# A change to a kernel

A Trainium2 kernel in Tile. Each change is traced through the code before it is run; then its result is given, and at the end why.

## The inputs

From the reference program:

~~~python
kernel_name = 'mk_perceiver_d2_seqx_r4_5ff850'
~~~

The reference program's inputs, by name, type and shape:

~~~text
x: float32 [64, 32, 256]
ctx_1024: float32 [64, 257, 256]
mask_BxSxS2_ik1: int32 [64, 32, 257]
L0_xattn_wq: float32 [256, 256]
L0_xattn_wk: float32 [256, 256]
L0_xattn_wv: float32 [256, 256]
L0_xattn_w_out: float32 [256, 256]
L0_attn_W1: float32 [256, 1536]
L0_attn_b1: float32 [1536]
L0_attn_W2: float32 [512, 256]
L0_attn_b2: float32 [256]
L0_attn_init_h: float32 [512]
L0_ffn_Wg: float32 [256, 8]
L0_ffn_W1: float32 [8, 256, 1024]
L0_ffn_b1: float32 [8, 1024]
L0_ffn_W2: float32 [8, 1024, 256]
L0_ffn_b2: float32 [8, 256]
L0_ffn_Ws1: float32 [256, 1024]
L0_ffn_bs1: float32 [1024]
L0_ffn_Ws2: float32 [1024, 256]
L0_ffn_bs2: float32 [256]
L1_xattn_wq: float32 [256, 256]
L1_xattn_bq: float32 [256]
L1_xattn_wk: float32 [256, 256]
L1_xattn_bk: float32 [256]
L1_xattn_wv: float32 [256, 256]
L1_xattn_bv: float32 [256]
L1_attn_Wq: float32 [256, 256]
L1_attn_bq: float32 [256]
L1_attn_Wk: float32 [256, 256]
L1_attn_bk: float32 [256]
L1_attn_Wv: float32 [256, 256]
L1_attn_bv: float32 [256]
L1_ffn_gate_w: float32 [16, 256]
L1_ffn_gate_bias: float32 [16]
L1_ffn_w1: float32 [16, 192, 256]
L1_ffn_w2: float32 [16, 256, 192]
L1_ffn_w3: float32 [16, 192, 256]
L1_ffn_ws1: float32 [192, 256]
L1_ffn_ws2: float32 [256, 192]
L1_ffn_ws3: float32 [192, 256]
~~~

## The kernel

This version passes the check below. Parts that the changes do not touch are left out, as marked.

~~~python
from contextlib import ExitStack
from types import SimpleNamespace
import numpy as np
import concourse.bass as bass
import concourse.tile as tile
from concourse import mybir
F32 = mybir.dt.float32
F32R = mybir.dt.float32r
I32 = mybir.dt.int32
U32 = mybir.dt.uint32
AF = mybir.ActivationFunctionType
ALU = mybir.AluOpType
AX = mybir.AxisListType
P = 128
B, S, D, KEYS = 64, 32, 256, 257
T = B * S
NT = T // P
NB = T // 512
KP = 258
EPS = 1e-5
NONE = 4096
ROUND = 1.5 * 2 ** 23
LN2 = 0.693359375, -2.12194440e-4
def f(ap):
    return ap.bitcast(F32)
# ... lines 26 to 48 left out
COFF, CARR = _consts()
def _kt(w):
    k, n = w.shape
    return np.ascontiguousarray(w.reshape(k // P, P, n).transpose(1, 0, 2))
def layouts(i):
# ... lines 54 to 70 left out
    def ffn1(u1, u3, u2):
        u1, u3, u2 = u1.T, u3.T, u2.T
        up = _kt(np.concatenate([u1[:, :P], u3[:, :P], u1[:, P:], u3[:, P:]], 1))
        dn = np.zeros((P, 2, D), np.float32)
        dn[:, 0] = u2[:P]
        dn[64:, 1] = u2[P:]
        return np.concatenate([up.reshape(P, 768), dn.reshape(P, 512)], 1)
# ... lines 78 to 84 left out
    def ffn0(a, c):
        return np.stack([_kt(a).reshape(P, 2, 1024)[:, 0], _kt(a).reshape(P, 2, 1024)[:, 1],
                         _kt(c).reshape(P, 2, 1024)[:, 0], _kt(c).reshape(P, 2, 1024)[:, 1]], 0)
# ... lines 88 to 90 left out
    o["m0_b2"] = i["L0_ffn_b2"]
    o["m0_sw"] = ffn0(ws1, ws2)
    o["m0_sb1"] = np.ascontiguousarray(i["L0_ffn_bs1"].reshape(8, P).T)
    o["m0_sb2"] = i["L0_ffn_bs2"].reshape(1, D)
    o["gru_w1"] = _kt(i["L0_attn_W1"])
# ... lines 96 to 100 left out
def split(k, pool, src, shape, tag, eng_l=None, bufs=None):
    nc = k.nc
    h = pool.tile(shape, F32R, name=tag + "H", tag=tag + "H", bufs=bufs)
    l = pool.tile(shape, F32R, name=tag + "L", tag=tag + "L", bufs=bufs)
    nc.scalar.copy(h, src)
    (eng_l or nc.vector).tensor_tensor(l, src, f(h), ALU.subtract)
    return h, l
def mm3(nc, out, chunks):
    n = len(chunks)
    for c, (lh, ll, rh, rl) in enumerate(chunks):
        nc.tensor.matmul(out, lhsT=ll, rhs=rh, start=(c == 0), stop=False)
        nc.tensor.matmul(out, lhsT=lh, rhs=rl, start=False, stop=False)
        last = nc.tensor.matmul(out, lhsT=lh, rhs=rh, start=False, stop=(c == n - 1))
    return last
def consts(k, pool, first, last):
    lo, hi = COFF[first][0], sum(COFF[last])
    c = pool.tile([P, hi - lo], F32, name="c_" + first)
    k.nc.sync.dma_start(out=c, in_=k.a["consts"][:, lo:hi])
    for n, (o, w) in COFF.items():
        if lo <= o < hi:
            setattr(k, n, c[:, o - lo:o - lo + w])
def setup(tc, ctx, a):
    nc = tc.nc
    k = SimpleNamespace(nc=nc, tc=tc, a=a)
    k.cp = ctx.enter_context(tc.tile_pool(name="const", bufs=1))
    k.ps = ctx.enter_context(tc.tile_pool(name="ps", bufs=1, space=bass.MemoryType.PSUM))
    k.tags, k.banks = {}, {"mm": [7]}
    k.dram = ctx.enter_context(tc.tile_pool(name="dram", bufs=1, space=bass.MemoryType.DRAM))
    k.xp = ctx.enter_context(tc.tile_pool(name="xp", bufs=1))
    k.xnp = ctx.enter_context(tc.tile_pool(name="xnp", bufs=1))
    k.lnp = ctx.enter_context(tc.tile_pool(name="lnp", bufs=3))
    consts(k, k.cp, "ident", "b4")
    k.nhalf = k.cp.tile([P, 1], F32, name="nhalf")
# ... lines 134 to 136 left out
    for t in range(NT):
        k.x.append(k.xp.tile([P, D], F32, name=f"x{t}"))
# ... lines 139 to 143 left out
def load_x(k, n):
    for t in range(k.loaded, n):
        k.nc.sync.dma_start(out=k.x[t], in_=k.a["x"][bass.ts(t, P), :])
    k.loaded = max(n, k.loaded)
def after(k, later, earlier):
    k.tc.add_manual_dep(
        later.ins, earlier.ins.name,
        mybir.DependencyInfo(mybir.DependencyClass.NoSync, mybir.DependencyReason.DATA), reason="order")
def table(k, number):
    load = k.nc.scalar.add_instruction(mybir.InstLoadActFuncSet(
        name=k.nc.get_next_instruction_name(), engine=mybir.EngineType.Activation, act_func_set_id=number))
    for i in k.group[1:] if k.group else ():
        after(k, load, i)
    k.group = [load]
def act(k, *args, **kw):
    i = k.nc.scalar.activation(*args, **kw)
    after(k, i, k.group[0])
    k.group.append(i)
EXPLN, SIGMOID, SILU = 6, 2, 18
def begin(k, tags):
    k.banks, at = {}, 0
    for tag, n in dict([*tags.values(), ("mm", 8 - sum(dict(tags.values()).values()))]).items():
        k.banks[tag] = list(range(at, at + n))
        at += n
    k.tags = {name: tag for name, (tag, _) in tags.items()}
    k.xnT, k.nxt = k.nxt, {}
def psum(k, name):
    turn = k.banks[k.tags.get(name, "mm")]
    turn.append(turn.pop(0))
    return k.ps.tile([P, 512], F32, name=name, tag=f"bank{turn[-1]}")
def layernorm(k, tiles, mult=None, places=None):
# ... lines 175 to 177 left out
    mv = k.lnp.tile([P, n, 2], F32, name=f"ln_mv{n}")
    for i, t in enumerate(tiles):
        st = k.lnp.tile([P, 6], F32, name="ln_st")
        nc.vector.bn_stats(st, k.x[t])
        nc.vector.bn_aggr(mv[:, i, :], st)
    ve = k.lnp.tile([P, n], F32, name=f"ln_ve{n}")
    rs = k.lnp.tile([P, n], F32, name=f"ln_rs{n}")
    nc.vector.tensor_scalar(ve, mv[:, :, 1], EPS, None, ALU.add)
    if k.newton:
        ln = k.lnp.tile([P, n], F32, name=f"ln_ln{n}")
# ... lines 188 to 192 left out
        nc.vector.tensor_tensor(rs, rs, ve, ALU.mult)
    else:
        k.pow = nc.gpsimd.tensor_tensor(rs, ve, k.nhalf.to_broadcast([P, n]), ALU.pow)
    if mult is not None:
        rs2 = k.lnp.tile([P, 1], F32, name="ln_rs2")
# ... lines 198 to 200 left out
    for i, t in enumerate(tiles):
        xn = (places[i] if places else k.lnp.tile([P, D + 5], F32, name="ln_xn", bufs=4))[:, :D]
        nc.vector.tensor_scalar(xn, k.x[t], mv[:, i, 0:1], rs[:, i:i + 1], ALU.subtract, ALU.mult)
        out.append(xn)
    return out
def ln_T(k, tiles, mult=None, into=None, slots=(0, 1, 2, 3), places=None):
    into = k.nxt if into is None else into
    nc = k.nc
    tiles = [tiles] if isinstance(tiles, int) else tiles
    xns = layernorm(k, tiles, mult, places)
    for t, xn in zip(tiles, xns):
        tb, ti = divmod(t, 4)
        if ti == 0:
            pool = k.xnp if slots[tb] < 4 else k.xnp4
            into[tb] = tuple(pool.tile([P, 2, 512], F32R, name=f"xn{v}{slots[tb]}") for v in "HL")
        h, l = into[tb]
# ... lines 217 to 221 left out
def xattn0(k, tail=None, meanwhile=None):
    nc, tc, a = k.nc, k.tc, k.a
    with ExitStack() as es:
        begin(k, {"pk": ("A", 2), "pv": ("A", 2), "psc": ("B", 2), "ptp": ("C", 2), "pav": ("D", 1)})
        wp = es.enter_context(tc.tile_pool(name="x0w", bufs=1))
        pp = es.enter_context(tc.tile_pool(name="x0", bufs=3))
        vlast = wp.tile([P, B, 2], F32, name="vlast")
        ncl = wp.tile([P, 2, B], F32, name="nclT")
        def last_values(wv):
            cl = wp.tile([P, 2, B], F32, name="clT")
            nc.scalar.dma_start(out=cl, in_=a["clastT"])
            nc.gpsimd.tensor_scalar(ncl, cl, -1.0, None, ALU.mult)
            pv = psum(k, "pvl")[:, :2 * B].rearrange("p (e b) -> p e b", e=2)
            for e in range(2):
                for d in range(2):
                    nc.tensor.matmul(pv[:, e, :], lhsT=wv[:, d, bass.ts(e, P)], rhs=cl[:, d, :],
                                     start=(d == 0), stop=(d == 1))
            nc.vector.tensor_copy(vlast, pv.rearrange("p e b -> p b e"))
        w = []
        for j in (1, 2, 0, 3):
            raw = wp.tile([P, 2, D], F32, name="w_x0", bufs=2)
            nc.scalar.dma_start(out=raw, in_=a["w_x0"][:, j])
            w.append((raw, split(k, wp, raw, [P, 2, D], f"w_x0_{j}", nc.vector)))
            if j == 2:
                last_values(raw)
        (kH, kL), (vH, vL), (qH, qL), (oH, oL) = [v for _, v in w]
        mdram = k.dram.tile([T, KEYS], F32, name="mdram")
        def prep(t):
            mi = pp.tile([P, KEYS], I32, name="mi", bufs=1)
            nc.sync.dma_start(out=mi, in_=a["mask"][bass.ts(t, P), :])
            eq = pp.tile([P, KEYS], F32, name="meq", bufs=2)
            nc.vector.tensor_scalar(eq, mi, 1.0, None, ALU.is_equal)
            keep = pp.tile([P, 1], F32, name="keep")
# ... lines 255 to 261 left out
        def qproj(tb):
            h, l = k.xnT[tb]
            Q = (pp.tile([P, 2, 512], F32R, name="QH", bufs=2), pp.tile([P, 2, 512], F32R, name="QL", bufs=2))
            for e in range(2):
                es_ = bass.ts(e, P)
                ps = psum(k, "pq")
                mm3(nc, ps, [(qH[:, d, es_], qL[:, d, es_], h[:, d, :], l[:, d, :]) for d in range(2)])
                nc.scalar.mul(Q[0][:, e, :], ps, -0.25)
                nc.vector.scalar_tensor_tensor(Q[1][:, e, :], ps, -0.25, f(Q[0][:, e, :]), ALU.mult, ALU.subtract)
            return Q
        def project(b, Q):
            ct = pp.tile([P, 2, KP], F32, name="ct", bufs=2)
            k.ct = nc.sync.dma_start(out=ct, in_=a["ctxT"][b])
            if b % 4 == 0:
                mbt[b // 4] = pp.tile([P, 4, KEYS], F32, name="mb", bufs=2)
# ... lines 277 to 280 left out
            cH = pp.tile([P, 2, KP], F32R, name="cxH", bufs=2)
            cL = pp.tile([P, 2, KP], F32R, name="cxL", bufs=2)
            for d in range(2):
                nc.scalar.activation(cH[:, d, :], ct[:, d, :], AF.Identity, bias=ncl[:, d, b:b + 1])
                if d == 0:
                    nc.vector.scalar_tensor_tensor(cL[:, d, :], ct[:, d, :], ncl[:, d, b:b + 1], f(cH[:, d, :]),
                                                   ALU.add, ALU.subtract)
                else:
                    nc.gpsimd.tensor_scalar(ct[:, d, :], ct[:, d, :], ncl[:, d, b:b + 1], None, ALU.add)
                    nc.gpsimd.tensor_tensor(cL[:, d, :], ct[:, d, :], f(cH[:, d, :]), ALU.subtract)
            kT = (pp.tile([P, 2, KP], F32R, name="KH", bufs=3), pp.tile([P, 2, KP], F32R, name="KL", bufs=3))
# ... lines 292 to 297 left out
            v = pp.tile([P, 2, D], F32, name="V", bufs=4)
# ... lines 299 to 305 left out
            for part, nm in zip(Q, ("qbH", "qbL")):
                qt = pp.tile([P, 2, 8, S], F32R, name=nm, bufs=2)
                nc.gpsimd.tensor_tensor(
                    qt, f(part[:, :, qs]).unsqueeze(2).to_broadcast([P, 2, 8, S]),
                    k.hm.unsqueeze(1).unsqueeze(3).to_broadcast([P, 2, 8, S]), ALU.mult)
                qb.append(qt)
            return mb, kT, v, qb
        def score(mb, kT, qb):
            sm = pp.tile([P, 4, KEYS], F32, name="sm", bufs=3)
            pr = sm
            nm = pp.tile([P, 4], F32, name="nmax")
            su = pp.tile([P, 4], F32, name="ssum")
# ... lines 318 to 328 left out
            rs = pp.tile([P, 4], F32, name="rsum")
# ... lines 330 to 333 left out
        def weigh(b, pr, v, av):
            bi = b % 4
            pT = pp.tile([P, 2, 512], F32, name="pT", bufs=1)
            for kt in range(2):
# ... lines 338 to 340 left out
                if kt == 0:
                    nc.scalar.copy(pT[:, kt, :], ps)
                else:
                    nc.vector.tensor_copy(pT[:, kt, :], ps)
            for p in range(8):
# ... lines 346 to 349 left out
        def finish(t, av):
            av4 = av.rearrange("p b j (r q) -> p (b j) r q", r=2)
            o = pp.tile([P, 8, S], F32, name="oT", bufs=1)
            nc.vector.tensor_scalar(o, av4[:, :, 0, :], k.pm[:, 0:1], None, ALU.mult)
            nc.vector.scalar_tensor_tensor(o, av4[:, :, 1, :], k.pm[:, 1:2], o, ALU.mult, ALU.add)
            vl = vlast[:, bass.ts(t, 4), :].rearrange("p b j -> p (b j)")
            nc.gpsimd.tensor_tensor(o, o, vl.unsqueeze(2).to_broadcast([P, 8, S]), ALU.add)
            o = o.rearrange("p (b j) q -> p j b q", j=2)
            h = pp.tile([P, 2, 4, S], F32R, name="ooH", bufs=1)
            l = pp.tile([P, 2, 4, S], F32R, name="ooL", bufs=1)
            nc.scalar.copy(h, o)
            nc.vector.tensor_tensor(l, o, f(h), ALU.subtract)
            h, l = (v.rearrange("p j b q -> p j (b q)") for v in (h, l))
            ps = psum(k, "po")[:, :D]
            mm3(nc, ps, [(h[:, j, :], l[:, j, :], oH[:, j, :], oL[:, j, :]) for j in range(2)])
            nc.vector.tensor_tensor(k.x[t], k.x[t], ps, ALU.add)
            if tail:
                tail(t)
        st, av, Q, mbt = {}, {}, {}, {}
        FIRST, STEP, QAT = 2, 3, 14
# ... lines 370 to 397 left out
def gru_weights(k, wp):
    nc, a = k.nc, k.a
    w = SimpleNamespace(up=[], down=[])
    src = a["gru_w1"].rearrange("p d (m n) -> p d m n", n=P)
    for g in range(3):
        for d in range(2):
            raw = wp.tile([P, 4, P], F32, name="gwraw", bufs=2)
            nc.sync.dma_start(out=raw, in_=src[:, d, 4 * g:4 * g + 4, :])
            h, l = (wp.tile([P, 4, P], F32R, name=f"gw1_{g}{d}{v}") for v in "HL")
            nc.scalar.mul(h, raw, -1.0 if g else 1.0)
            if g:
                nc.vector.scalar_tensor_tensor(l, raw, -1.0, f(h), ALU.mult, ALU.subtract)
            else:
                nc.gpsimd.tensor_tensor(l, raw, f(h), ALU.subtract)
            w.up.append((h, l))
    for i in range(2):
        raw = wp.tile([P, 4, P], F32, name="gwraw", bufs=2).rearrange("p m n -> p (m n)").rearrange("p (j n) -> p j n", j=2)
        nc.sync.dma_start(out=raw, in_=a["gru_w2"][:, 2 * i:2 * i + 2, :])
        w.down.append(split(k, wp, raw, [P, 2, D], f"gw2_{i}", nc.gpsimd))
    w.b1 = wp.tile([P, 12], F32, name="gb1")
    nc.sync.dma_start(out=w.b1, in_=a["gru_b1"])
    w.b2 = wp.tile([P, D], F32, name="gb2")
    nc.sync.dma_start(out=w.b2, in_=a["gru_b2"].partition_broadcast(P))
    w.h0 = wp.tile([P, 4], F32, name="gh0")
    nc.sync.dma_start(out=w.h0, in_=a["gru_h0"])
    w.nb1 = wp.tile([P, 12], F32, name="gnb1")
    nc.vector.tensor_scalar(w.nb1, w.b1, -1.0, None, ALU.mult)
    w.hb1 = wp.tile([P, 4], F32, name="ghb1")
    nc.vector.tensor_scalar(w.hb1, w.b1[:, 0:4], 0.5, None, ALU.add)
    return w
def gru(k, w, tail=None):
    nc, tc, a = k.nc, k.tc, k.a
    with ExitStack() as es:
        begin(k, {"pf": ("A", 2), "pi": ("B", 2), "ph": ("C", 1), "py": ("D", 1), "plog": ("R", 1), "prank": ("R", 1)})
        pp = es.enter_context(tc.tile_pool(name="g", bufs=2))
        g0 = pp.tile([P, 4], F32, name="gg0", bufs=1)
        z = {}
        def proj(tb, m, name):
            h, l = k.xnT[tb]
            ps = psum(k, name)
            mm3(nc, ps, [(w.up[m // 4 * 2 + d][0][:, m % 4, :], w.up[m // 4 * 2 + d][1][:, m % 4, :], h[:, d, :], l[:, d, :])
                         for d in range(2)])
            return ps
        def gates(tb):
            for t in range(4 * tb, 4 * tb + 4):
                nc.gpsimd.tensor_tensor(k.x[t], k.x[t], w.b2, ALU.add)
            for j in range(4):
                ab = pp.tile([P, 2, 512], F32, name="gab")
# ... lines 446 to 450 left out
                ln = pp.tile([P, 2, 512], F32, name="gln")
# ... lines 452 to 455 left out
                z[tb, j] = pp.tile([P, 512], F32, name="gz", bufs=9)
                nc.gpsimd.tensor_tensor(z[tb, j], ln[:, 0, :], ln[:, 1, :], ALU.subtract)
        def recur(tb):
            hs = []
            for j in range(4):
                ph = proj(tb, j, "ph")
                av = pp.tile([P, 512], F32, name="ga")
                bv = pp.tile([P, 512], F32, name="gb")
                g = pp.tile([P, 512], F32, name="gg")
                zt = z.pop((tb, j))
                act(k, av, zt, AF.Sigmoid, scale=-1.0)
                act(k, bv, zt, AF.Sigmoid)
                act(k, g, ph, AF.Sigmoid, bias=w.b1[:, j:j + 1])
                nc.vector.scalar_tensor_tensor(g, ph, w.hb1[:, j:j + 1], g, ALU.add, ALU.max)
                nc.gpsimd.tensor_tensor(g, g, bv, ALU.mult)
# ... lines 471 to 474 left out
                h = pp.tile([P, 512], F32, name="gh")
                nc.vector.tensor_tensor_scan(h, av, g, 0.0, ALU.mult, ALU.add)
                hs.append(split(k, pp, h, [P, 512], "ghs", bufs=6))
            for ti in range(4):
                t = 4 * tb + ti
# ... lines 480 to 488 left out
        g0s = pp.tile([P, 4], F32, name="g0s", bufs=1)
        g0h = pp.tile([P, 4], F32, name="g0h", bufs=1)
# ... lines 491 to 500 left out
def width(K):
    return D + 2 * K + 1
def most(K, E):
    return K * T // 256 + E - 1
def clear(k, pool):
    k.slots = {E: k.dram.tile([most(K, E) * 256, width(K)], F32, name=f"slots{E}") for K, E in ((2, 8), (4, 16))}
    zero = pool.tile([P, width(4)], F32, name="r_zero")
    k.nc.gpsimd.memset(zero, 0.0)
    for to in k.slots.values():
        w = 2 * to.shape[1]
        to = to.rearrange("(p n) w -> p (n w)", p=P)
        for i in range(to.shape[1] // w):
            yield
            dma = k.nc.sync.dma_start(out=to[:, bass.ts(i, w)].rearrange("p (n w) -> p n w", n=2),
                                      in_=zero[:, :w // 2].unsqueeze(1).to_broadcast([P, 2, w // 2]))
            after(k, dma, k.ct)
class Router:
    def __init__(self, k, pool, K, E, gate):
        nc = k.nc
        self.k, self.pool, self.K, self.E, self.slots = k, pool, K, E, k.slots[E]
        self.W, self.NBLK = width(K), most(K, E)
        consts(k, pool, "before", "last")
        wg = pool.tile([P, 2, E], F32, name="r_g")
        nc.sync.dma_start(out=wg, in_=gate)
        self.g = split(k, pool, wg, [P, 2, E], "r_g")
        self.ex, self.first, self.off = (pool.tile([P, E], F32, name=f"r_{v}0") for v in ("ex", "first", "off"))
        self.total = pool.tile([P, 1], F32, name="r_total0")
        for v in (self.ex, self.first, self.off, self.total):
            nc.gpsimd.memset(v, 0.0)
        self.num = pool.tile([P, NT], I32, name="r_num")
        nc.vector.tensor_scalar(self.num, k.tok1, float(NONE - 1), None, ALU.add)
        self.past = pool.tile([P, NT, E], F32, name="r_past")
        nc.gpsimd.memset(self.past, 0.0)
        self.queue, self.done = [], []
    def send(self, n=None):
        for pos, row in self.queue[:n]:
            i = self.k.nc.gpsimd.indirect_dma_start(
                out=self.slots, out_offset=bass.IndirectOffsetOnAxis(ap=pos, axis=0), in_=row, in_offset=None)
            if not self.k.newton:
                after(self.k, i, self.k.pow)
            for o in self.done:
                self.k.tc.declare_no_dep(i.ins, o.ins, reason="every choice writes a place of its own")
            self.done.append(i)
        self.queue = self.queue[n:] if n else []
    def t(self, name, shape, dt=F32, bufs=2):
        return self.pool.tile(shape, dt, name="r_" + name, bufs=bufs)
# ... lines 547 to 562 left out
    def rows(self, n):
        if self.W == D + 5:
            self.row = [self.k.lnp.tile([P, self.W], F32, name="ln_xn", bufs=4) for _ in range(n)]
        else:
            self.row = [self.t("row", [P, self.W], bufs=6) for _ in range(n)]
        return self.row
    def logits(self, xT, tiles):
        nc = self.k.nc
        h, l = xT
        gH, gL = self.g
        ps = psum(self.k, "plog")[:, :len(tiles) * self.E].rearrange("p (t e) -> p t e", e=self.E)
        for i, t in enumerate(tiles):
            ts = bass.ts(t, P)
            self.asked = mm3(nc, ps[:, i, :], [(h[:, d, ts], l[:, d, ts], gH[:, d, :], gL[:, d, :]) for d in range(2)])
        return ps
    def place(self, g, val):
# ... lines 579 to 589 left out
        io = k.iota[:, :E].unsqueeze(1).to_broadcast([P, n * K, E])
        nc.vector.tensor_tensor(oh.rearrange("p k t e -> p (k t) e"),
                                xf.rearrange("p k t -> p (k t)").unsqueeze(2).to_broadcast([P, n * K, E]), io, ALU.is_equal)
        asg = self.t("asg", [P, n, E])
        nc.vector.tensor_reduce(asg, oh.rearrange("p k t e -> p t e k"), AX.X, ALU.add)
        for t in range(n):
            nc.gpsimd.tensor_copy(row[t][:, D + K:D + 2 * K], xf[:, :, t])
            nc.gpsimd.tensor_copy(row[t].bitcast(I32)[:, D + 2 * K:], self.num[:, g + t:g + t + 1])
        pr = psum(k, "prank")[:, :(n + 1) * E].rearrange("p (t e) -> p t e", e=E)
        nc.tensor.matmul(pr, lhsT=k.ident, rhs=self.ex.unsqueeze(1).to_broadcast([P, n + 1, E]), start=True, stop=False)
        nc.tensor.matmul(pr[:, 0:n], lhsT=k.before, rhs=asg, start=False, stop=False)
        for t in range(n):
            nc.tensor.matmul(pr[:, t + 1:], lhsT=k.ones, rhs=asg[:, t:t + 1, :].to_broadcast([P, n - t, E]),
                             start=False, stop=(t == n - 1))
        nb8 = self.t("nb8", [P, E, 8])
        nc.vector.tensor_tensor(nb8, pr[:, n, :].unsqueeze(2).to_broadcast([P, E, 8]),
                                k.mult.unsqueeze(1).to_broadcast([P, E, 8]), ALU.is_gt)
        first = self.t("first", [P, E])
        nc.vector.tensor_reduce(first, nb8, AX.X, ALU.add)
        new = self.t("new", [P, E])
        nc.vector.tensor_tensor(new, first, self.first, ALU.subtract)
        end = self.t("end", [P, E])
        nc.vector.tensor_tensor_scan(end, k.ones[:, :E], new, self.total, ALU.mult, ALU.add)
        off = self.t("off", [P, E])
        nc.vector.tensor_tensor(off, end, first, ALU.subtract)
        less = self.t("less", [P, E])
        nc.vector.tensor_tensor(less, self.off, off, ALU.subtract)
        flat = "p t e -> p (t e)"
        wide = lambda v: v.unsqueeze(1).to_broadcast([P, n, E])
        slot = self.t("slot", [P, n, E])
        nc.vector.scalar_tensor_tensor(slot, pr[:, 0:n], 1.0 / 256, wide(self.first), ALU.mult, ALU.is_lt)
        nc.vector.tensor_tensor(slot, slot, wide(less), ALU.mult)
        nc.vector.tensor_tensor(slot, slot, wide(off), ALU.add)
        nc.vector.scalar_tensor_tensor(slot, slot, 256.0, pr[:, 0:n], ALU.mult, ALU.add)
        pick = self.t("pick", [P, K, n, E])
        nc.vector.tensor_tensor(pick.rearrange("p k t e -> p k (t e)"), oh.rearrange("p k t e -> p k (t e)"),
                                slot.rearrange(flat).unsqueeze(1).to_broadcast([P, K, n * E]), ALU.mult)
        posf = self.t("posf", [P, K, n])
        nc.vector.tensor_reduce(posf, pick, AX.X, ALU.add)
        pos = self.t("pos", [P, K, n], I32)
        self.placed = nc.vector.tensor_copy(pos, posf)
        self.ex = self.t("ex", [P, E])
        nc.vector.tensor_copy(self.ex, pr[:, n])
        nc.vector.tensor_scalar(self.past[:, g // n, :], end, k.part, None, ALU.is_le)
        nc.vector.scalar_tensor_tensor(new, new, 1.0, less, ALU.min, ALU.mult)
        self.off2 = self.t("off2", [P, E])
        nc.vector.tensor_tensor(self.off2, self.off, new, ALU.subtract)
        self.first, self.off, self.total = first, self.off2, end[:, E - 1:E]
        if g == 0:
            self.early = self.experts(1)
        self.queue += [(pos[:, j, t:t + 1], row[t]) for t in range(n) for j in range(K)]
        return oh, mx
    def finish(self):
        k, E, N = self.k, self.E, self.NBLK
        nc = k.nc
        self.send()
        self.eb = self.experts(NT)
        self.used = self.t("used", [1, 1], I32, 1)
        nc.vector.tensor_copy(self.used, self.total[0:1])
        ebf = self.t("ebf", [P, 1], bufs=1)
        nc.vector.tensor_copy(ebf, self.eb)
        dg = self.t("ebd", [P, N], bufs=1)
        nc.vector.tensor_scalar(dg, k.ident[:, :N], ebf, None, ALU.mult)
        ps = psum(k, "prank")[:, :N]
        nc.tensor.matmul(ps, lhsT=k.ones, rhs=dg, start=True, stop=True)
        self.expert = self.t("expert", [P, N], bufs=1)
        self.known = nc.vector.tensor_copy(self.expert, ps)
    def experts(self, steps):
        nc = self.k.nc
        sm = self.t("ebs", [P, 1])
        nc.vector.tensor_reduce(sm, self.past[:, :steps, :].rearrange("p s e -> p (s e)"), AX.X, ALU.add)
        eb = self.t("eb", [P, 1], I32)
        nc.vector.tensor_copy(eb, sm)
        nc.vector.tensor_scalar(eb, eb, self.E - 1, None, ALU.bitwise_and)
        return eb
    def expert_of(self, blk):
        eb = self.early if blk < self.K else self.eb
        return self.k.nc.values_load(eb[blk:blk + 1, 0:1], engines=[mybir.EngineType.SP], min_val=0, max_val=self.E - 1)
    def rest(self, blk, make):
        used = self.k.nc.values_load(self.used[0:1, 0:1], min_val=0, max_val=self.NBLK)
        with self.k.tc.If(used > blk):
            make()
class Rows:
    def __init__(self, k, pool, r, *sums):
        self.k, self.pool, self.r, self.sums = k, pool, r, sums
    def load(self, u, blk):
        u.row = self.pool.tile([P, 2, self.r.W], F32, name="xg", bufs=3)
        self.k.nc.sync.dma_start(out=u.row, in_=self.r.slots[bass.ts(blk, 256), :].rearrange("(s p) w -> p s w", s=2))
    def turn(self, u, blk):
        k, r, K = self.k, self.r, self.r.K
        nc = k.nc
        pt = psum(k, "pxt").rearrange("p (d n) -> p d n", d=2)
        for s in range(2):
            for d in range(2):
                nc.tensor.transpose(pt[:, d, bass.ts(s, P)], u.row[:, s, bass.ts(d, P)], k.ident)
        u.x = split(k, self.pool, pt, [P, 2, 256], "xg")
        w = self.pool.tile([P, 2, K], F32, name="xgw", bufs=2)
        nc.vector.scalar_tensor_tensor(w, u.row[:, :, D + K:D + 2 * K], r.expert[:, blk:blk + 1], u.row[:, :, D:D + K],
                                       ALU.is_equal, ALU.mult)
        u.share = self.pool.tile([P, 2], F32, name="share", bufs=4)
        nc.vector.tensor_reduce(u.share, w, AX.X, ALU.add)
        u.to = self.pool.tile([P, 2], I32, name="to", bufs=5)
        nc.vector.tensor_scalar(u.to, u.row.bitcast(I32)[:, :, D + 2 * K], NONE, None, ALU.bitwise_xor)
    def add(self, u, blk, y):
        both = [self.k.nc.gpsimd.indirect_dma_start(
            out=self.sums[blk % len(self.sums)], out_offset=bass.IndirectOffsetOnAxis(ap=u.to[:, s:s + 1], axis=0),
            in_=y[:, s, :], in_offset=None, bounds_check=T - 1, oob_is_err=False, compute_op=ALU.add) for s in range(2)]
        self.k.tc.declare_no_dep(both[1].ins, both[0].ins, reason="an expert's slots hold different tokens")
class Lazy:
    def __init__(self, *makers):
        self.makers, self.made = makers, {}
    def __getitem__(self, i):
        if i not in self.made:
            self.made[i] = self.makers[i]()
        return self.made[i]
def moe0_router(k, pool):
    return Router(k, pool, 2, 8, k.a["m0_g"])
def moe0_route(k, r, g, n):
    nc = k.nc
    E, K = r.E, r.K
    lg = r.t("lg", [P, n, E + K])
    nc.vector.tensor_copy(lg[:, :, :E], r.logits(k.nxt[g // 4], range(g % 4, g % 4 + n)))
    _, mx = r.place(g, lg[:, :, :E])
    nc.vector.tensor_tensor(lg[:, :, E:], mx[:, :, :K], mx[:, :, 0:1].to_broadcast([P, n, K]), ALU.subtract)
    nc.vector.tensor_tensor(lg[:, :, :E], lg[:, :, :E], mx[:, :, 0:1].to_broadcast([P, n, E]), ALU.subtract)
    lg = r.exp(lg.rearrange("p t e -> p (t e)")).rearrange("p (t e) -> p t e", t=n)
    sm = r.t("sm", [P, n])
    nc.vector.tensor_reduce(sm, lg[:, :, :E], AX.X, ALU.add)
    nc.vector.reciprocal(sm, sm)
    top = r.t("top", [P, n, K])
    nc.vector.tensor_tensor(top, lg[:, :, E:], sm.unsqueeze(2).to_broadcast([P, n, K]), ALU.mult)
    nc.vector.tensor_tensor(sm, top[:, :, 0], top[:, :, 1], ALU.add)
    nc.vector.tensor_scalar(sm, sm, 1e-9, None, ALU.add)
    nc.vector.reciprocal(sm, sm)
    for t in range(n):
        nc.vector.tensor_scalar(r.row[t][:, D:D + K], top[:, t, :], sm[:, t:t + 1], None, ALU.mult)
def moe0(k, r, tail):
    nc, tc, a = k.nc, k.tc, k.a
    E, K, NBLK = r.E, r.K, r.NBLK
    with ExitStack() as es:
        begin(k, {"pxt": ("A", 1), "ph": ("B", 4), "py": ("C", 2)})
        wp = es.enter_context(tc.tile_pool(name="m0k", bufs=1))
        pp = es.enter_context(tc.tile_pool(name="m0", bufs=2))
        sums = k.dram.tile([T, D], F32, name="sums")
        rows = Rows(k, pp, r, sums)
        sb2 = wp.tile([P, D], F32, name="m0sb2")
        nc.sync.dma_start(out=sb2, in_=a["m0_sb2"].partition_broadcast(P))
        nc.vector.tensor_scalar(sb2, sb2, 0.1, None, ALU.mult)
        r.finish()
        table(k, SILU)
        def load(src, b1src, b2src=None):
            raw = []
            for c in range(4):
                w = pp.tile([P, 1024], F32, name="wraw", bufs=4)
                nc.sync.dma_start(out=w, in_=src(c))
                raw.append(w)
            b1 = pp.tile([P, 8], F32, name="b1", bufs=4)
            nc.sync.dma_start(out=b1, in_=b1src)
            b2 = None
            if b2src is not None:
                b2 = pp.tile([P, D], F32, name="b2", bufs=4)
                nc.sync.dma_start(out=b2, in_=b2src)
            hl = Lazy(*[lambda c=c: split(k, pp, raw[c], [P, 1024], "w", nc.gpsimd if c == 3 else nc.vector, 6)
                        for c in range(4)])
            return hl, b1, b2
        def up(u, fp):
            xH, xL = u.x
            hl, b1, _ = u.w
            ph = psum(k, "ph").rearrange("p (f n) -> p f n", f=2)
            hf = pp.tile([P, 2, 256], F32, name="hf")
            for q in range(2):
                f_ = 2 * fp + q
                mm3(nc, ph[:, q, :], [(hl[d][0][:, bass.ts(f_, P)], hl[d][1][:, bass.ts(f_, P)], xH[:, d, :], xL[:, d, :])
                                      for d in range(2)])
                act(k, hf[:, q, :], ph[:, q, :], AF.Silu, bias=b1[:, f_:f_ + 1])
            u.h.append(split(k, pp, hf, [P, 2, 256], "hs", bufs=8))
        def down(u, s):
            hl = u.w[0]
            if s == 0:
                u.y = psum(k, "py").rearrange("p (s d) -> p s d", s=2)
            ss = bass.ts(s, P)
            mm3(nc, u.y[:, s, :], [(u.h[f_ // 2][0][:, f_ % 2, ss], u.h[f_ // 2][1][:, f_ % 2, ss],
                                    hl[2 + f_ // 4][0][:, bass.ts(f_ % 4, D)], hl[2 + f_ // 4][1][:, bass.ts(f_ % 4, D)])
                                   for f_ in range(8)])
        def shared(u0, u1):
            w = []
            def start(u, n):
                if n == u0:
                    w.append(load(lambda c: a["m0_sw"][c], a["m0_sb1"]))
                u.w = w[0]
                h, l = k.xnT[n // 2]
                u.x = tuple(v[:, :, bass.ts(n % 2, 256)] for v in (h, l))
            def end(u, n):
                for s in range(2):
                    t = 2 * n + s
                    nc.vector.scalar_tensor_tensor(k.x[t], u.y[:, s, :], 0.1, k.x[t], ALU.mult, ALU.add)
                    if t < EARLY:
                        save(t)
            return [(n, start, lambda u, n: None, end) for n in range(u0, u1)]
        def experts(first, limit):
            def start(u, blk):
                e = r.expert_of(blk)
                es_ = bass.ds(e, 1)
                u.w = load(lambda c: a["m0_w"][es_, c].rearrange("e p n -> p (e n)"),
                           a["m0_b1"][es_].rearrange("e p n -> p (e n)"),
                           a["m0_b2"][es_].rearrange("e n -> (e n)").partition_broadcast(P))
                rows.load(u, blk)
            def end(u, blk):
                y = pp.tile([P, 2, D], F32, name="y")
                nc.vector.tensor_tensor(y, u.y, u.w[2].unsqueeze(1).to_broadcast([P, 2, D]), ALU.add)
                for s in range(2):
                    nc.gpsimd.tensor_scalar(y[:, s, :], y[:, s, :], u.share[:, s:s + 1], None, ALU.mult)
                rows.add(u, blk, y)
            return [(blk, start, rows.turn, end) for blk in range(first, limit)]
        def run(jobs):
            units = []
            def begin_unit(i):
                u = SimpleNamespace(h=[])
                units.append(u)
                jobs[i][1](u, jobs[i][0])
            begin_unit(0)
            for i in range(len(jobs) + 1):
                cur = units[i] if i < len(jobs) else None
                if i == 0:
                    jobs[0][2](cur, jobs[0][0])
                if i + 1 < len(jobs):
                    begin_unit(i + 1)
                if cur:
                    for fp in range(2):
                        up(cur, fp)
                        cur.w[0][2 + fp]
                if i:
                    prev = units[i - 1]
                    down(prev, 0)
                    down(prev, 1)
                    jobs[i - 1][3](prev, jobs[i - 1][0])
                if cur:
                    for fp in range(2, 4):
                        up(cur, fp)
                        if i + 1 < len(jobs):
                            units[i + 1].w[0][fp - 2]
                            if fp == 2:
                                jobs[i + 1][2](units[i + 1], jobs[i + 1][0])
        EARLY = 8
        def save(t):
            nc.sync.dma_start(out=sums[bass.ts(t, P), :], in_=k.x[t])
        for t in range(NT):
            nc.gpsimd.tensor_tensor(k.x[t], k.x[t], sb2, ALU.add)
        for t in range(EARLY, NT):
            save(t)
        run(shared(0, EARLY // 2) + experts(0, 19))
        r.rest(19, lambda: (run(experts(19, 20)), r.rest(20, lambda: run(experts(20, NBLK)))))
        for t in range(NT):
            nc.sync.dma_start(out=k.x[t], in_=sums[bass.ts(t, P), :])
        for t in range(EARLY):
            tail(t)
        run(shared(EARLY // 2, 8))
        for t in range(EARLY, NT):
            tail(t)
def attentions1(k, tail):
    nc, tc, a = k.nc, k.tc, k.a
    with ExitStack() as es:
        begin(k, {**{'pq': ('A', 2), 'psc': ('B', 1), 'ptp': ('C', 1), 'pav': ('D', 1), 'po': ('E', 1), 'pv': ('E', 1), 'plog': ('R', 1), 'prank': ('R', 1)}})
        mid = {}
        k.newton = True
        wp = es.enter_context(tc.tile_pool(name="l1w", bufs=1))
        pp = es.enter_context(tc.tile_pool(name="l1", bufs=2))
        table(k, EXPLN)
        def weights(name):
            w = wp.tile([P, 3, 2, D], F32, name="l1w")
            nc.sync.dma_start(out=w, in_=a[name + "_w"])
            b = wp.tile([P, 2, 2], F32, name=name + "b")
            nc.sync.dma_start(out=b, in_=a[name + "_b"])
            bv = wp.tile([P, D], F32, name=name + "bv")
            nc.sync.dma_start(out=bv, in_=a[name + "_bv"].partition_broadcast(P))
            return [split(k, wp, w[:, j], [P, 2, D], f"{name}w{j}") for j in range(3)], b, bv
        ((qH, qL), (kH, kL), (vH, vL)), xb, xbv = weights("x1")
        bk16 = wp.tile([P, 2], F32, name="x1bk")
        nc.vector.tensor_scalar(bk16, xb[:, 1, :], -1.0 / 16.0, None, ALU.mult)
        def queries(tb):
            h, l = k.xnT[tb]
            q = pp.tile([P, 2, 512], F32, name="q", bufs=1)
            for e in range(2):
                es_ = bass.ts(e, P)
                ps = psum(k, "pq")
                mm3(nc, ps, [(qH[:, d, es_], qL[:, d, es_], h[:, d, :], l[:, d, :]) for d in range(2)])
                nc.scalar.activation(q[:, e, :], ps, AF.Identity, bias=xb[:, 0, e:e + 1])
            gH, gL = split(k, pp, q, [P, 2, 512], "qs", bufs=1)
            c = pp.tile([P, 4], F32, name="qbk")
            ps = psum(k, "pq")[:, 0:4]
            for ti in range(4):
                for e in range(2):
                    nc.tensor.matmul(ps[:, ti:ti + 1], lhsT=q[:, e, bass.ts(ti, P)], rhs=bk16[:, e:e + 1],
                                     start=(e == 0), stop=(e == 1))
            nc.vector.tensor_copy(c, ps)
            qk = pp.tile([P, 2, 512], F32, name="qk")
            for d in range(2):
                ds_ = bass.ts(d, P)
                ps = psum(k, "pq")
                mm3(nc, ps, [(kH[:, e, ds_], kL[:, e, ds_], gH[:, e, :], gL[:, e, :]) for e in range(2)])
                nc.scalar.mul(qk[:, d, :], ps, -1.0 / 16.0)
            cl = pp.tile([4, 4, D], F32, name="x1cl")
            nc.sync.dma_start(out=cl, in_=a["clast"][:, bass.ts(tb, 4), :])
            return qk, c, cl
        def softmax(ps, bias, n):
            sc = pp.tile([P, n], F32, name=f"sc{n}")
            mn, su, rs = (pp.tile([P, 1], F32, name=f"s{v}{n}") for v in ("mn", "su", "rs"))
            nc.vector.tensor_tensor_reduce(out=sc, in0=ps, in1=bias, scale=1.0, scalar=3.0e38,
                                           op0=ALU.add, op1=ALU.min, accum_out=mn)
            act(k, sc, sc, AF.Exp, bias=mn, scale=-1.0, accum_out=su)
            nc.vector.reciprocal(rs, su)
            return sc, rs
        def xscore(t, qk, c, cl):
            ct, cn = [], []
            for hf in range(2):
                v = pp.tile([P, 2, 2, KP], F32, name="ct1", bufs=5)
                nc.sync.dma_start(out=v, in_=a["ctxT"][bass.ts(2 * t + hf, 2)].rearrange("b p d n -> p b d n"))
                ct.append(v)
            for hf in range(2):
                v = pp.tile([P, 2, 2, D], F32, name="cn1", bufs=5)
                nc.sync.dma_start(out=v, in_=a["ctxN"][t][:, bass.ts(hf, 2)])
                cn.append(v)
            ps = psum(k, "psc")[:, :KEYS]
            for d in range(2):
                for b in range(4):
                    nc.tensor.matmul(ps[bass.ts(b, S), :], lhsT=qk[:, d, bass.ds((t % 4) * P + b * S, S)],
                                     rhs=ct[b // 2][:, b % 2, d, :KEYS], start=(d == 0), stop=(d == 1))
            pr, rs = softmax(ps, c[:, t % 4:t % 4 + 1].to_broadcast([P, KEYS]), KEYS)
            return cn, pr, rs, cl
        def xweigh(t, cn, pr, rs, cl):
            pl = pp.tile([P, 4], F32, name="pl1")
            nc.vector.tensor_scalar(pl, k.b4, pr[:, KEYS - 1:KEYS], None, ALU.mult)
            ps = psum(k, "ptp")
            for kt in range(2):
                nc.tensor.transpose(ps[:, bass.ts(kt, P)], pr[:, bass.ts(kt, P)], k.ident)
            nc.tensor.transpose(ps[:4, 2 * P:3 * P], pl, k.ident)
            pT = pp.tile([P, 2, P], F32, name="pT1")
            nc.scalar.copy(pT, ps[:, :2 * P].rearrange("p (k n) -> p k n", k=2))
            plT = pp.tile([4, P], F32, name="plT1")
            nc.scalar.copy(plT, ps[:4, 2 * P:3 * P])
            av = psum(k, "pav")[:, :D]
            nc.tensor.matmul(av, lhsT=plT, rhs=cl[:, t % 4, :], start=True, stop=False)
            for kt in range(2):
                for b in range(4):
                    nc.tensor.matmul(av[bass.ts(b, S), :], lhsT=pT[:, kt, bass.ts(b, S)], rhs=cn[b // 2][:, b % 2, kt, :],
                                     start=False, stop=(kt == 1))
            o = pp.tile([P, D], F32, name="o1")
            nc.scalar.mul(o, av, rs)
            ps = psum(k, "ptp")[:, :D].rearrange("p (d n) -> p d n", d=2)
            for d in range(2):
                nc.tensor.transpose(ps[:, d, :], o[:, bass.ts(d, P)], k.ident)
            oH, oL = split(k, pp, ps, [P, 2, P], "os1")
            nc.gpsimd.tensor_tensor(k.x[t], k.x[t], xbv, ALU.add)
            ps = psum(k, "po")[:, :D]
            mm3(nc, ps, [(oH[:, d, :], oL[:, d, :], vH[:, d, :], vL[:, d, :]) for d in range(2)])
            nc.vector.tensor_tensor(k.x[t], k.x[t], ps, ALU.add)
            ln_T(k, t, into=mid, slots=(4, 0, 2, 0))
        def project(t):
            h, l = (v[:, :, bass.ds(t % 4 * P, 256)] for v in mid[t // 4])
            qk = pp.tile([P, 2, 2, 256], F32, name="qk1")
            for n in range(2):
                wH, wL = sw[n]
                for e in range(2):
                    es_ = bass.ts(e, P)
                    ps = psum(k, "pq")[:, :256]
                    mm3(nc, ps, [(wH[:, d, es_], wL[:, d, es_], h[:, d, :], l[:, d, :]) for d in range(2)])
                    nc.scalar.activation(qk[:, n, e, :], ps, AF.Identity, bias=(bq16 if n == 0 else sb[:, 1])[:, e:e + 1],
                                         scale=-1.0 / 16.0 if n == 0 else 1.0)
            return qk
        def sscore(t, qk):
            h, l = mid[t // 4]
            ts = bass.ts(t % 4, P)
            qs = bass.ts(t % 2, P)
            wH, wL = sw[2]
            pv = psum(k, "pv")[:, :D]
            mm3(nc, pv, [(h[:, d, ts], l[:, d, ts], wH[:, d, :], wL[:, d, :]) for d in range(2)])
            v = pp.tile([P, D], F32, name="v1")
            nc.scalar.copy(v, pv)
            ps = psum(k, "psc")[:, :P]
            for e in range(2):
                nc.tensor.matmul(ps, lhsT=qk[:, 0, e, qs], rhs=qk[:, 1, e, qs], start=(e == 0), stop=(e == 1))
            return v, *softmax(ps, k.causal, P)
        def sweigh(t, v, pr, rs):
            ps = psum(k, "ptp")[:, :P]
            nc.tensor.transpose(ps, pr, k.ident)
            pT = pp.tile([P, P], F32, name="pa1")
            nc.scalar.copy(pT, ps)
            av = psum(k, "pav")[:, :D]
            nc.tensor.matmul(av, lhsT=pT, rhs=v, start=True, stop=True)
            nc.gpsimd.tensor_tensor(k.x[t], k.x[t], sbv, ALU.add)
            nc.vector.scalar_tensor_tensor(k.x[t], av, rs, k.x[t], ALU.mult, ALU.add)
            tail(t)
        cross, own = {}, {}
        LAG = 4
        for i in range(NT + LAG + 1):
            if i < NT:
                if i == 0:
                    q = queries(0)
                if i % 4 == 0 and i:
                    q = qn
                cross[i] = xscore(i, *q)
                if i % 4 == 1 and i + 4 < NT:
                    qn = queries(i // 4 + 1)
            if i == 0:
                sw, sb, sbv = weights("a1")
                consts(k, wp, "causal", "causal")
                bq16 = wp.tile([P, 2], F32, name="a1bq")
# ... lines 997 to 1006 left out
def moe1_router(k, pool):
    r = Router(k, pool, 4, 16, k.a["m1_g"])
    r.gb = pool.tile([P, 16], F32, name="r_gb")
    k.nc.sync.dma_start(out=r.gb, in_=k.a["m1_gb"].partition_broadcast(P))
    return r
def moe1_route(k, r, g, n):
    nc = k.nc
    E, K, G = r.E, r.K, 4
# ... lines 1015 to 1058 left out
def moe1(k, r, out):
    nc, tc, a = k.nc, k.tc, k.a
    E, K, NBLK = r.E, r.K, r.NBLK
    with ExitStack() as es:
        EARLY = 8
        begin(k, {"plog": ("A", 2), "prank": ("A", 2), "pxt": ("A", 2), "ph": ("B", 4), "py": ("C", 2)})
        pp = es.enter_context(tc.tile_pool(name="m1", bufs=2))
        sums = k.dram.tile([T, D], F32, name="sums1")
# ... lines 1067 to 1070 left out
        def load(src):
            raw = pp.tile([P, 1280], F32, name="w1raw", bufs=4)
            nc.sync.dma_start(out=raw, in_=src)
            def half(lo, hi, nm):
                h, l = split(k, pp, raw[:, lo:hi], [P, hi - lo], "w1" + nm, bufs=3)
                return [v.rearrange("p (d n) -> p d n", d=2) for v in (h, l)]
            return Lazy(lambda: half(0, 768, "u"), lambda: half(768, 1280, "d"))
        def up(u):
            xH, xL = u.x
# ... lines 1080 to 1085 left out
            hf = pp.tile([P, 2, 256], F32, name="hf1", bufs=3)
# ... lines 1087 to 1090 left out
            hH = pp.tile([P, 2, 256], F32R, name="h1H", bufs=3)
            hL = pp.tile([P, 2, 256], F32R, name="h1L", bufs=3)
# ... lines 1093 to 1096 left out
        def down(u):
            hH, hL = u.h
            dH, dL = u.w[1]
            u.y = psum(k, "py").rearrange("p (s d) -> p s d", s=2)
            for s in range(2):
                ss = bass.ts(s, P)
                mm3(nc, u.y[:, s, :], [(hH[q, i, ss], hL[q, i, ss], dH[q, i, :], dL[q, i, :])
                                       for i, q in ((0, slice(0, P)), (1, slice(64, P)))])
        def shared(first, last):
            w = []
            def start(u, n):
                if n == first:
                    w.append(load(a["m1_sw"]))
                u.w = w[0]
                h, l = k.xnT[n // 2]
                u.x = tuple(v[:, :, bass.ts(n % 2, 256)] for v in (h, l))
            def end(u, n):
                y = pp.tile([P, 2, D], F32, name="y1", bufs=4)
                nc.scalar.copy(y, u.y)
                nc.sync.dma_start(out=sums[bass.ts(n, 256), :].rearrange("(s p) d -> p s d", s=2), in_=y)
            return [(n, start, lambda u, n: None, end) for n in range(first, last)]
        def experts(first, limit):
            def start(u, blk):
                if blk == 0:
                    with tc.high_priority():
                        r.finish()
                e = r.expert_of(blk)
                u.w = load(a["m1_w"][bass.ds(e, 1)].rearrange("e p n -> p (e n)"))
                rows.load(u, blk)
            def end(u, blk):
                y = pp.tile([P, 2, D], F32, name="y1", bufs=4)
                for s in range(2):
                    nc.scalar.mul(y[:, s, :], u.y[:, s, :], u.share[:, s:s + 1])
                rows.add(u, blk, y)
            return [(blk, start, rows.turn, end) for blk in range(first, limit)]
        def run(jobs):
            n = len(jobs)
            units = {}
            for i in range(n + 2):
                if i < n:
                    units[i] = SimpleNamespace()
                    jobs[i][1](units[i], jobs[i][0])
                if 1 <= i <= n:
                    u = units[i - 1]
                    jobs[i - 1][2](u, jobs[i - 1][0])
                    if n > USUAL:
                        with tc.issue_after((r.known if i > EARLY else turned).ins):
                            u.w[0], u.w[1]
                        with tc.issue_after(r.placed.ins), tc.issue_after(r.asked.ins):
                            up(u)
                    else:
                        u.w[0], u.w[1]
                        up(u)
                if i >= 2:
                    u = units.pop(i - 2)
                    down(u)
                    jobs[i - 2][3](u, jobs[i - 2][0])
        USUAL = 40
        run(shared(0, 8) + experts(0, USUAL))
        r.rest(40, lambda: (run(experts(40, 42)), r.rest(42, lambda: run(experts(42, NBLK)))))
        nc.gpsimd.dma_start(out=out, in_=sums, accum_op=ALU.add, max_dma_last_dim=2048)
AFTER_X0 = (1, 0, 2, 3)
def tail0(k, r, t):
    ln_T(k, [t, t + 1], slots=AFTER_X0, places=r.rows(2))
    r.send()
    moe0_route(k, r, t, 2)
def tail1(k, r, t, out):
    k.nc.sync.dma_start(out=out[bass.ts(t, P), :], in_=k.x[t])
    if t % 2 == 0:
        r.places = r.rows(2)
    ln_T(k, t, slots=(1, 3, 4, 2), places=[r.places[t % 2]])
    r.send(r.K)
    if t % 2 == 1:
        moe1_route(k, r, t - 1, 2)
def body(tc, a, out):
    with ExitStack() as es:
        k = setup(tc, es, a)
        with tc.tile_pool(name="m0r", bufs=1) as pool:
# ... lines 1175 to 1177 left out
            with tc.tile_pool(name="gw", bufs=1) as gp:
                w = []
                def meanwhile(i):
                    if i == 36:
                        w.append(gru_weights(k, gp))
                    if 4 <= i:
                        next(zeros, None)
                        if i % 4 == 0:
                            next(zeros, None)
                xattn0(k, lambda t: ln_T(k, t, slots=AFTER_X0), meanwhile)
                gru(k, w[0], lambda t: tail0(k, r, t))
            moe0(k, r, lambda t: ln_T(k, t))
        with tc.tile_pool(name="xnp4", bufs=1) as k.xnp4, tc.tile_pool(name="m1r", bufs=1) as pool:
            r = moe1_router(k, pool)
            attentions1(k, lambda t: tail1(k, r, t, out))
            moe1(k, r, out)
def kernel(**inputs):
    import concourse.bacc as bacc
    from concourse.bass_utils import run_bass_kernel_spmd
    arrays = {n + "_dram": np.ascontiguousarray(v) for n, v in layouts({n: np.asarray(v) for n, v in inputs.items()}).items()}
    nc = bacc.Bacc("TRN2", target_bir_lowering=False, num_devices=1)
    a = {n.removesuffix("_dram"): nc.dram_tensor(n, v.shape, mybir.dt.from_np(v.dtype), kind="ExternalInput").ap()
         for n, v in arrays.items()}
    out = nc.dram_tensor("out_dram", (T, D), F32, kind="ExternalOutput").ap()
    with tile.TileContext(nc, schedule_with_timeline_sim=True) as tc:
        body(tc, a, out)
    r = run_bass_kernel_spmd(nc, [arrays], core_ids=[0])
    return r.results[0]["out_dram"].reshape(B, S, D)
~~~

## The check

Each version is built for the chip and then run in the instruction-level simulator with its race detector on. The run must end, and the outputs must be finite and agree with the reference within bounds. A version can fail by a data race, a semaphore race, a deadlock, NaN or inf, wrong values, a read of memory that it has not written, or a refusal by the build. The simulator fills memory that was never written with NaN and refuses most reads of bytes that still belong to an earlier tile. Tile gives a tile its slot at its first write; tiles of one tag take their slots in the order in which the code first writes them, while other ready work may be reordered; a deadlock over slots is found when the kernel is built.

## Change 1, to the kernel above

~~~diff
--- before.py
+++ after.py
@@ -737,13 +737,13 @@
         nc.vector.tensor_scalar(sb2, sb2, 0.1, None, ALU.mult)
         r.finish()
         table(k, SILU)
-        def load(src, b1src, b2src=None):
+        def load(src, b1src, b2src=None, name="wraw"):
             raw = []
             for c in range(4):
-                w = pp.tile([P, 1024], F32, name="wraw", bufs=4)
+                w = pp.tile([P, 1024], F32, name=name, bufs=4)
                 nc.sync.dma_start(out=w, in_=src(c))
                 raw.append(w)
-            b1 = pp.tile([P, 8], F32, name="b1", bufs=4)
+            b1 = pp.tile([P, 8], F32, name="b1" + name, bufs=4)
             nc.sync.dma_start(out=b1, in_=b1src)
             b2 = None
             if b2src is not None:
@@ -772,11 +772,9 @@
                                     hl[2 + f_ // 4][0][:, bass.ts(f_ % 4, D)], hl[2 + f_ // 4][1][:, bass.ts(f_ % 4, D)])
                                    for f_ in range(8)])
         def shared(u0, u1):
-            w = []
+            w = load(lambda c: a["m0_sw"][c], a["m0_sb1"], name="wraw" if u0 == 0 else "wlate")
             def start(u, n):
-                if n == u0:
-                    w.append(load(lambda c: a["m0_sw"][c], a["m0_sb1"]))
-                u.w = w[0]
+                u.w = w
                 h, l = k.xnT[n // 2]
                 u.x = tuple(v[:, :, bass.ts(n % 2, 256)] for v in (h, l))
             def end(u, n):
@@ -838,12 +836,13 @@
         for t in range(EARLY, NT):
             save(t)
         run(shared(0, EARLY // 2) + experts(0, 19))
+        late = shared(EARLY // 2, 8)
         r.rest(19, lambda: (run(experts(19, 20)), r.rest(20, lambda: run(experts(20, NBLK)))))
         for t in range(NT):
             nc.sync.dma_start(out=k.x[t], in_=sums[bass.ts(t, P), :])
         for t in range(EARLY):
             tail(t)
-        run(shared(EARLY // 2, 8))
+        run(late)
         for t in range(EARLY, NT):
             tail(t)
 def attentions1(k, tail):
~~~

### Trace

1. Hunks in order.
 - `load` gains `name="wraw"`. The raw tiles `[P, 1024]` take that name with 4 slots, and the bias tile becomes `"b1" + name`, 4 slots of `[P, 8]`.
 - `shared` calls `load` when its job list is built. It uses `"wraw"` for `u0 == 0` and `"wlate"` otherwise, and `start` sets `u.w = w` with no list.
 - `late = shared(EARLY // 2, 8)` is placed after the first `run` and before `r.rest(19, ...)`.
 - `run(late)` replaces `run(shared(EARLY // 2, 8))`, at the same place as before.

2. Python values. `load` returns `(hl, b1, b2)`, so `w` is a tuple. `up` unpacks `hl, b1, _ = u.w`, `down` takes `u.w[0]`, and `run` uses `cur.w[0][2 + fp]`. All three fit a tuple of three with a `Lazy` first. The local `w` inside `load` is a separate scope. `src(c)` is evaluated at once, and the split lambdas bind `c=c`. `EARLY = 8` is assigned before either call of `shared`, so 4 and 8 are known.

3. First run, load order. Previously `begin_unit(0)` issued the load at n=0. Now `shared(0, 4)` issues it while the argument of `run` is built, and `experts(0, 19)` only builds a list. No instruction lies between the two points, so the wraw order is shared, block 0, block 1 and so on, as before.

4. Does a slot of "wraw" now wait on something later? For unit 3 (the last shared one), `begin_unit(4)` writes four wraw tiles for block 0. The shared raws were split in unit 0: `up` makes 0 and 1, and `cur.w[0][2 + fp]` makes 2 and 3. Their four slots are therefore free. At block 1, block 0's raws 0 and 1 were split at the end of unit 3 by `units[i + 1].w[0][fp - 2]`. Its raws 2 and 3 are split in unit 4 after block 1's loads appear in the code. Block 1's third and fourth loads need the slots of block 0's raws 2 and 3, whose splits need only "w" slots.

5. Can those "w" slots close a cycle? The tags are `wH` and `wL`, 6 slots each. Shared splits hold 4, and block 0's splits 0 and 1 take the other 2. Block 0's splits 2 and 3 take shared's slots 0 and 1, last read by unit 3's `up` at fp=3. Those reads come earlier and need no load of block 1. Unit 3's `down` reads shared halves 2 and 3, reused only by block 1's splits 0 and 1 at the end of unit 4, after `down(prev, 1)`. No wait goes backward.

6. The late load. After block 18 the code writes four "wlate" tiles and one "b1wlate". Each is the first use of its tag, with 4 fresh slots for 4 tiles and one of 4 for the bias. Can the sync-queue DMA block on a slot? No: no earlier tile has these tags, so the blocks inside the `If` cannot be waiting for them or holding them.

7. Who uses them across the conditionals? With the branch taken or not, wlate keeps its bytes. The old code loaded the raws after the branches. The new one writes them before and reads them after, both outside the `If`. The tiles in `k.xnT[2..3]` and `k.x` also live across it. Tile tracks each tile's accesses and emits the waits, so the split reads follow the full DMA completion. The Trainium skill's DMA page asks for that completion semaphore, and nothing here bypasses it.

8. Are any splits made early or inside a branch? `Lazy.__getitem__` runs only from `up`, `down` or `run`. For `late` the first call is `up(cur, 0)` in `run(late)`, outside the `If`. `made` is therefore filled on the unconditional path. Middle and last trips: unit n=5 and unit n=7 reuse the cached four pairs and create none. The w slots follow the old order: splits 0, 1, 2, 3 after the last expert block.

9. Bias lifetimes. The late `b1` is read by every `act(... bias=b1[:, f_:f_ + 1])` for n=4..7 and no later tile takes its tag. For the experts, `b1wraw` has the 4 slots that `b1` had. The first shared bias ends with unit 3; block 3's bias is the fifth tile and takes that slot, so it waits only for older reads. `b2` is None for shared, so tag `b2` is untouched.

10. Space in bytes per partition, pool m0. wraw is 4·4096 = 16384 and wlate 16384. wH and wL are 2·6·4096 = 49152. b2 is 4096, hf 4096, hsH and hsL 2·8·2048 = 32768, and y 4096. xg is 3·2112 = 6336, xgH and xgL 8192, and the two biases with xgw, share and to about 608. The sum is 142112. Adding sb2 1024, xp 16·1024 = 16384, xnp 8·4096 = 32768 and ln_xn 4·1056 = 4224 gives 196512.

11. The limit is 224 − 16, about 208 KiB, as the Trainium skill's SBUF page gives it for trn2. That leaves about 16,300 for the constants, the small layernorm tiles and m0r. The printed router tiles are small: past 512, nb8 2·256, expert and ebd under 100 each, zero rows about 1088, the others 32 to 128 times their slots. With the constants (matrices of 512 bytes) roughly 10 KB is plausible. `_consts`, `setup` and parts of `place` and `layernorm` are left out, so the exact total cannot be formed. The gw pool and the attention pools are closed by then. The printed sizes show room.

12. Data and hazards. `a["m0_sw"]` and `a["m0_sb1"]` are inputs that nothing writes, so reading them earlier is safe. The DMAs remain fp32 to fp32 on sync, with the same shapes. The `sums` saves, the accumulating scatters and the reload of `k.x` stay in their old order. The late `end` saves nothing, since t ≥ 8. The PSUM tags `ph`, `py` and `pxt` and their turns are unchanged, because `load` takes no bank.

13. Weighing. The riskiest new access is the split's read of wlate after the two conditionals, written before them. The `name=name` tag closes it, because only `late` uses "wlate" and its four tiles fill four slots. No slot cycle, stale tile or changed arithmetic was found. The one remaining doubt is the 16.1 KiB of growth against a partly unseen total, which the printed lines suggest fits. The forecast is a pass.

Verdict before the run: it passes the check (chance of passing: 84 in 100).

### Result

The version passed the check.

## Why change 1 passed

A near version deadlocked:

~~~text
DeadlockException: Deadlock detected!
Tile b1_14869 (needed by I-14850, BassTileConditionalBlock from kernel.py::670) is waiting for a slot of tag 'b1' (without tag= or offset=, a tile's tag is its name) of pool 'm0' (bufs=4); only 1 of that tag's slots is held (by b1_14834), but this control-flow block can't start until as many are free as its body uses.
If the tiles on a line above must be live at the same time, raise bufs= for their tag or give some of them another tag.
  line 1201, in kernel: with tile.TileContext(nc, schedule_with_timeline_sim=True) as tc:
~~~

From that version to this one:

~~~diff
--- before.py
+++ after.py
@@ -744,5 +744,5 @@
                 nc.sync.dma_start(out=w, in_=src(c))
                 raw.append(w)
-            b1 = pp.tile([P, 8], F32, name="b1", bufs=4)
+            b1 = pp.tile([P, 8], F32, name="b1" + name, bufs=4)
             nc.sync.dma_start(out=b1, in_=b1src)
             b2 = None
~~~

The easy place to break is the span in which the late shared load stays live across the conditional. `late = shared(EARLY // 2, 8)` now writes its tiles before `r.rest(19, ...)`, and `run(late)` reads them afterwards.

The body under `r.rest(19, ...)` contains `experts(19, 20)` and, nested, `experts(20, NBLK)`. `most(2, 8)` gives 2·2048/256 + 7 = 23, so these are blocks 19, 20, 21 and 22: four calls of `load` and four bias tiles. The message supplies the rule: the control-flow block cannot start until as many slots of a tag are free as its body uses.

In the near version all biases were named `"b1"`, with `bufs=4`. The message reports one slot held, so three were free, while the code's count for the body is four. The holder `b1_14834` is likely the late shared bias, which is released only after `run(late)`, behind the block.

`name="b1" + name` separates them. The late bias takes a slot of `b1wlate`, and the branch uses only `b1wraw`, whose earlier biases can all be released before the block starts. `name=name` does the same for the raw weights: the four late ones sit in `wlate`, leaving the four `wraw` slots to the branch. The splits are made by `Lazy` only inside `run(late)`, so no late `w` slot is held across the block.

On a chip. No chip run of this version is shown, and a pass in the simulator leaves that open.

The trace in hindsight. The forecast was right. Step 6 decided it: the late tiles, bias included, have tags that blocks inside the `If` "cannot be waiting for" or holding. Step 7 adds that `wlate` keeps its bytes with the branch taken or not, and step 8 that no late split precedes the branch.



The gap is in step 9. It checks biases one slot at a time and does not ask how many slots the whole conditional needs at entry: four, for blocks 19 to 22. So the trace never shows why a separate bias tag is necessary.

Steps 10 and 11 recount correctly to 196512 and about 16,300 bytes; the rest rested on left-out `_consts`, `setup`, `place` and `layernorm` plus an estimate. The pass settles that the kernel fits.

To carry over. When a load is moved ahead of a Tile conditional and read after it, count for each of its tags the slots that the whole body uses (one per tile, nested branches included, but never more than the tag's `bufs`: the body here writes sixteen `wraw` tiles through four slots), and check that that many slots are free while the moved tile is held, small tiles such as a bias included.
